# A change to a kernel

A Trainium2 kernel in raw Bass. Each change is traced through the code before it is run; then its result is given, and at the end why.

## The inputs

From the reference program:

~~~python
kernel_name = 'mk_xattn_seq_d2_seqx_r8_ae75f2'
~~~

The reference program's inputs, by name, type and shape:

~~~text
x: float32 [4, 256, 256]
ctx_2048: float32 [4, 256, 256]
mask_1x1xSxS2_fc1: float32 [1, 1, 256, 256]
mask_Bx1xSxS2_ff1: float32 [4, 1, 256, 256]
L0_xattn_ln1_s: float32 [256]
L0_xattn_ln1_b: float32 [256]
L0_xattn_w_qkv: float32 [256, 768]
L0_xattn_b_qkv: float32 [768]
L0_xattn_w_ao: float32 [256, 256]
L0_xattn_b_ao: float32 [256]
L0_xattn_ln2_s: float32 [256]
L0_xattn_ln2_b: float32 [256]
L0_xattn_w_q: float32 [256, 256]
L0_xattn_b_q: float32 [256]
L0_xattn_w_kv: float32 [256, 512]
L0_xattn_b_kv: float32 [512]
L0_xattn_w_co: float32 [256, 256]
L0_xattn_b_co: float32 [256]
L0_xattn_ln3_s: float32 [256]
L0_xattn_ln3_b: float32 [256]
L0_xattn_w1: float32 [256, 1024]
L0_xattn_b1: float32 [1024]
L0_xattn_w2: float32 [1024, 256]
L0_xattn_b2: float32 [256]
L1_xattn_ln1_scale: float32 [256]
L1_xattn_ln1_offset: float32 [256]
L1_xattn_wq1: float32 [256, 2048]
L1_xattn_bq1: float32 [2048]
L1_xattn_wk1: float32 [256, 2048]
L1_xattn_bk1: float32 [2048]
L1_xattn_wv1: float32 [256, 2048]
L1_xattn_bv1: float32 [2048]
L1_xattn_wo1: float32 [2048, 256]
L1_xattn_bo1: float32 [256]
L1_xattn_bias_k1: float32 [1, 1, 16, 128]
L1_xattn_bias_v1: float32 [1, 1, 16, 128]
L1_xattn_ln2_scale: float32 [256]
L1_xattn_ln2_offset: float32 [256]
L1_xattn_wq2: float32 [256, 2048]
L1_xattn_bq2: float32 [2048]
L1_xattn_wk2: float32 [256, 2048]
L1_xattn_bk2: float32 [2048]
L1_xattn_wv2: float32 [256, 2048]
L1_xattn_bv2: float32 [2048]
L1_xattn_wo2: float32 [2048, 256]
L1_xattn_bo2: float32 [256]
L1_xattn_bias_k2: float32 [1, 1, 16, 128]
L1_xattn_bias_v2: float32 [1, 1, 16, 128]
L1_xattn_ln_mlp_scale: float32 [256]
L1_xattn_ln_mlp_offset: float32 [256]
L1_xattn_w_fc1: float32 [256, 1024]
L1_xattn_b_fc1: float32 [1024]
L1_xattn_w_fc2: float32 [1024, 256]
L1_xattn_b_fc2: float32 [256]
~~~

## The kernel

This version passes the check below. Parts that the changes do not touch are left out, as marked.

~~~python
from contextlib import ExitStack
import concourse.bass as bass
import concourse.mybir as mybir
P = 128
B, S, D = 4, 256, 256
TOK = B * S
NT = TOK // P
KD = D // P
QT = S // P
H0, HD0 = 16, 16
H1, HD1 = 16, 128
FF = 1024
# ... lines 13 to 21 left out
SP = S + 2
# ... lines 23 to 32 left out
def build(nc, x_in, enc_in, mask_self, mask_cross, consts, vec_in, row_in, w_qkv_in, w_ao_in, w_q_in, w_kv_in,
          w_co_in, w1_in, w2_in, wf1_in, wf2_in, wqk_in, wv_in, wo_in, vb_in, out):
# ... lines 35 to 39 left out
    with ExitStack() as ctx:
        def sb(name, shape, dt=f32):
            return in_turn.enter_context(nc.sbuf_tensor(name, shape, dt))
        def sem(name):
            return ctx.enter_context(nc.semaphore(name))
        in_turn = ctx
        x_acc = sb("x_acc", [P, NT, D])
        encT = sb("encT", [P, KD, TOK], f32)
# ... lines 48 to 50 left out
        ident = const[:, 0:P]
        head_rows = [const[:, P + j:P + j + 1] for j in range(HG)]
        vec = sb("vec", [P, NVEC])
        row = sb("row", [1, len(ROWS), D])
        ones = sb("ones", [1, P])
        neg_half = sb("neg_half", [P, NT])
        zeros = sb("zeros", [P, 1])
        stats = sb("stats", [P, NT, 6])
        mean_var = sb("mean_var", [P, NT, 2])
        var_eps = sb("var_eps", [P, NT])
        rstd = sb("rstd", [P, NT])
        xn = sb("xn", [P, NT, D])
# ... lines 63 to 68 stand in the diff
        raw_vb = sb("raw_vb", [P, 2, 2 * HD1])
        bkh = sb("bkh", [P, PH * H1], f32r)
        bkl = sb("bkl", [P, PH * H1], f32r)
        in_turn = ExitStack()
        gelu_h = sb("gelu_h", [P, NF, CH], f32r)
        in_turn.close()
        in_turn = ctx
        ch = sb("ch", [P, 2, TOK], f32r)
        cl = sb("cl", [P, 2, TOK], f32r)
        first = ExitStack()
        in_turn = first
        w_qkv = sb("w_qkv", [P, KD, 3 * D])
        w_ao = sb("w_ao", [P, KD, D])
        w_q = sb("w_q", [P, KD, D])
        w_kv = sb("w_kv", [P, KD, 2 * D])
        w_co = sb("w_co", [P, KD, D])
# ... lines 85 to 91 left out
        msk_next, msk, pen = sb("msk_next", [P, QT, S]), sb("msk", [P, QT, S]), sb("pen", [P, QT, S])
# ... lines 93 to 107 left out
        w_down_h, w_down_l = sb("w_down_h", [P, NF, D], f32r), sb("w_down_l", [P, NF, D], f32r)
# ... lines 109 to 116 left out
        vh = sb("vh", [P, NT, 2 * HD1], f32r)
        vl = sb("vl", [P, NT, 2 * HD1], f32r)
        pr = [sb(f"pr{i}", [P, QT, S + 1]) for i in range(4)]
        wqk_h = [sb(f"wqk_h{i}", [P, 2, KD, HD1], f32r) for i in range(2)]
        wqk_l = [sb(f"wqk_l{i}", [P, 2, KD, HD1], f32r) for i in range(2)]
        wv_h = sb("wv_h", [P, KD, 2 * HD1], f32r)
        wv_l = sb("wv_l", [P, KD, 2 * HD1], f32r)
        wo_h = sb("wo_h", [P, 2, D], f32r)
        wo_l = sb("wo_l", [P, 2, D], f32r)
        v_bias = sb("v_bias", [P, 2 * HD1])
        vt = [sb(f"vt{i}", [P, 2, 2 * HD1]) for i in range(2)]
        mx = sb("mx", [P, 4, QT])
        nm = sb("nm", [P, 4, QT])
        sums = sb("sums", [P, 4, QT])
        rs = sb("rs", [P, 4, QT])
        pn = [sb(f"pn{i}", [P, QT, S]) for i in range(2)]
# ... lines 133 to 138 stand in the diff
        d_qk = [sem("d_qk0"), sem("d_qk1")]
        d_v, d_o, d_vb, d_out = sem("d_v"), sem("d_o"), sem("d_vb"), sem("d_out")
        init = sem("init")
        enc_mm, enc_ev = sem("enc_mm"), sem("enc_ev")
        enc_hi, enc_lo = sem("enc_hi"), sem("enc_lo")
        ln_st, ln_mv, ln_eps, ln_rstd, ln_xn = (sem(n) for n in ("ln_st", "ln_mv", "ln_eps", "ln_rstd", "ln_xn"))
        ln_mm, ln_ev = sem("ln_mm"), sem("ln_ev")
        h_hi, h_lo = sem("h_hi"), sem("h_lo")
        a_encb, a_mask = sem("a_encb"), sem("a_mask")
        a_qmm, a_qev, a_kmm, a_kev, a_vmm, a_vev = (sem(n) for n in ("a_qmm", "a_qev", "a_kmm", "a_kev", "a_vmm", "a_vev"))
        a_kp, a_s, a_t, a_u, a_p, a_rs, a_pn, a_tmm, a_tev, a_pv, a_cev = (sem(n) for n in (
            "a_kp", "a_s", "a_t", "a_u", "a_p", "a_rs", "a_pn", "a_tmm", "a_tev", "a_pv", "a_cev"))
        a_qhi, a_khi = sem("a_qhi"), sem("a_khi")
        a_zero = sem("a_zero")
        a_omm, a_x = sem("a_omm"), sem("a_x")
        m_up, m_gelu, m_ghi, m_glo, m_down, m_x = (sem(n) for n in ("m_up", "m_gelu", "m_ghi", "m_glo", "m_down", "m_x"))
        m_whi, m_wlo = sem("m_whi"), sem("m_wlo")
        w_qk, w_v, w_o, w_vb, kb = (sem(n) for n in ("w_qk", "w_v", "w_o", "w_vb", "kb"))
        g_mm, g_hi, g_lo = sem("g_mm"), sem("g_hi"), sem("g_lo")
        v_mm, v_t, v_hi, v_lo = sem("v_mm"), sem("v_t"), sem("v_hi"), sem("v_lo")
        s_mm, s_max, s_nm, s_exp, s_rs, s_pn = (sem(n) for n in ("s_mm", "s_max", "s_nm", "s_exp", "s_rs", "s_pn"))
        t_mm, t_hi, t_lo = sem("t_mm"), sem("t_hi"), sem("t_lo")
        pv_mm, c_hi, c_lo = sem("pv_mm"), sem("c_hi"), sem("c_lo")
        o_mm, o_x = sem("o_mm"), sem("o_x")
# ... lines 163 to 168 left out
        HALF = NT // 2
        def ln_l0(a, b):
            return (a, 2 * a, QT, 2 * b, 0)
        def ln_half(k, half):
            return (2 * B + 2 * k + half, 4 * B + NT * k + HALF * half, HALF, HALF * half, HALF * half)
        def before(a, kind, b):
            return (0, B - 1) if isinstance(a, int) and a == B else (kind, b - 1)
# ... lines 176 to 179 left out
        def held(eng, reg, value):
            if isinstance(value, int):
# ... lines 182 to 191 left out
                with eng.Fori(1, B - 1) as b:
                    attention(b + B, 1, b, False, (1, b + 1))
                attention(2 * B - 1, 1, B - 1, False, None)
            return loop
        def weight_part(i):
            if i < NF // 2:
                at = slice(i * 2 * P, (i + 1) * 2 * P)
                return tuple(w[:, :, at] for w in (w_up, w_up_h, w_up_l))
            at = slice(2 * i - NF, 2 * i - NF + 2)
            return tuple(w[:, at, :] for w in (w_down, w_down_h, w_down_l))
        block = ctx.enter_context(nc.Block())
# ... lines 203 to 213 stand in the diff
                for i in range(2):
                    if not first:
                        sp.wait_ge(w_qk, n * 4 + 2 * i - 2)
                    sp.dma_start(raw_qk[i][:, :, :, :], wqk_in[ds(n * 2 + i, 1)].rearrange(
                        "a p (c k m) -> p (a c) k m", c=2, k=KD)).then_inc(d_qk[i], 16)
                    if i == 0:
                        if not first:
                            sp.wait_ge(w_v, n * 2)
                        sp.dma_start(raw_v[:, :, :], wv_in[ds(n, 1)].rearrange(
                            "a p (k m) -> p (a k) m", k=KD)).then_inc(d_v, 16)
                        if not first:
                            sp.wait_ge(w_vb, n)
                        sp.dma_start(raw_vb[:, :, :], vb_in[ds(n, 1)].rearrange(
                            "a (c m) -> a c m", c=2).to_broadcast([P, 2, 2 * HD1])).then_inc(d_vb, 16)
                if not first:
                    sp.wait_ge(w_o, n * 2)
                sp.dma_start(raw_o[:, :, :], wo_in[ds(n, 1)].rearrange(
                    "a p (c m) -> p (a c) m", c=2)).then_inc(d_o, 16)
            load_pair(0, True)
            sp.wait_ge(a_mask, 2)
            sp.dma_start(msk_next[:, :, :], mask_cross[0:S, :].rearrange("(t p) k -> p t k", p=P)).then_inc(d_m, 16)
            with sp.Fori(1, B) as b:
                count = held(sp, count_reg, b * 2 + 2)
                sp.wait_ge(d_x, 16)
                sp.wait_ge(a_mask, count)
                sp.dma_start(msk_next[:, :, :], mask_cross[ds(b * S, S), :].rearrange(
                    "(t p) k -> p t k", p=P)).then_inc(d_m, 16)
            sp.wait_ge(m_wlo, NF)
            sp.dma_start(w_up[:, :, :], wf1_in.rearrange("(k p) n -> p k n", p=P)).then_inc(d_up2, 16)
            sp.dma_start(w_down[:, :, :], wf2_in.rearrange("(k p) n -> p k n", p=P)).then_inc(d_up2, 16)
            with sp.Fori(1, PH * PAIRS) as n:
                load_pair(n, False)
            for j in range(NT // 2):
                sp.wait_ge(m_x, NT // 2 + j + 1)
                sp.dma_start(out[2 * j * P:(2 * j + 2) * P, :].rearrange("(t p) d -> p t d", p=P),
                             x_acc[:, 2 * j:2 * j + 2, :]).then_inc(d_out, 16)
            sp.wait_ge(d_out, 16 * (NT // 2))
        @block.gpsimd
        def _(pool):
# ... lines 253 to 263 left out
            pool.tensor_scalar(bkh[:, :], vec[:, VEC["bias_k"]:VEC["bias_k"] + PH * H1], 1.0, 1.0,
                               ALU.mult, ALU.mult).then_inc(init, 1)
            pool.wait_ge(init, 4)
            pool.tensor_tensor(bkl[:, :], vec[:, VEC["bias_k"]:VEC["bias_k"] + PH * H1], bkh[:, :],
                               ALU.subtract).then_inc(init, 1)
            def layer_norm(call):
                c, t0, n, _, at = call
                count = held(pool, count_reg, t0 + n)
                pool.wait_ge(init, 3)
                pool.wait_ge(ln_mv, count)
                pool.tensor_scalar(var_eps[:, at:at + n], mean_var[:, at:at + n, 1], 1.0, EPS, ALU.mult,
# ... lines 275 to 281 stand in the diff
                    count = held(pool, count_reg, unit + 1)
                else:
                    count = None
                if isinstance(g, int) and g < 4:
                    used = None
                else:
                    used = held(pool, other_reg, g - 3)
                pool.wait_ge(init, 3)
                if count is not None:
                    pool.wait_ge(a_kev, count)
                if used is not None:
                    pool.wait_ge(a_s, used)
                for dst, src in ((kph, kxh), (kpl, kxl)):
                    pool.tensor_scalar(dst[h % 4][:, :], src[:, h // HG, :], head_rows[h % HG],
                                       -float(HD0) ** -0.5, ALU.mult, ALU.mult).then_inc(a_kp, 1)
            def normalise(g, h):
                count = held(pool, count_reg, g + 1)
                turned = None if isinstance(g, int) and g < 4 else held(pool, other_reg, g - 3)
# ... lines 300 to 306 left out
            def attention0(a, kind, b, first, next):
                g = a * H0
                if first:
                    layer_norm(ln_l0(0, 0))
                    key_rows(0, 0, 0)
                    key_rows(1, 1, 0)
                for s in range(H0):
                    if s + 2 < H0:
                        key_rows(g + s + 2, s + 2, a * 2 + (s + 2) // HG)
                    elif next is not None:
                        key_rows(g + s + 2, s + 2 - H0, a * 2 + 2)
                    if s >= 1:
                        normalise(g + s - 1, s - 1)
                    elif not first:
                        normalise(g - 1, H0 - 1)
# ... lines 322 to 327 stand in the diff
                        layer_norm(ln_half(0, 0))
                if next is None:
                    normalise(g + H0 - 1, H0 - 1)
            all_l0(attention0)(pool)
            def mlp_weights_lo(m, parts):
                for i in parts:
                    raw, hi, lo = weight_part(i)
                    pool.wait_ge(m_whi, NF * m + i + 1)
                    pool.tensor_tensor(lo, raw, hi, ALU.subtract).then_inc(m_wlo, 1)
            mlp_weights_lo(0, range(NF // 2))
            layer_norm(ln_half(0, 1))
            mlp_weights_lo(0, range(NF // 2, NF))
            pool.wait_ge(enc_hi, 1)
            pool.tensor_tensor(encTl[:, :, :], encT[:, :, :], encTh[:, :, :], ALU.subtract).then_inc(enc_lo, 1)
            layer_norm(ln_half(1, 0))
# ... lines 343 to 357 left out
            def key_bias(n, c, scores_done):
# ... lines 359 to 361 left out
                for dst, src in ((kh, bkh), (kl, bkl)):
                    pool.tensor_copy(dst[:, :, 2 * c:2 * c + 2, S:SP], src[:, ds(n * 2, 2)].unsqueeze(
# ... lines 364 to 377 left out
            def pair(n, first, last):
                for s in range(STEPS):
                    g = n * STEPS + s
                    if s >= 1 or not first:
                        norm(g - 1, (s - 1) % STEPS)
                    if s == 0:
                        key_bias(n, 1, g)
                    if s == 1 and not first:
                        value_lo(n, 1)
                    if s == 3:
                        value_lo(n, 2)
                    if not last:
                        if s == 2:
                            qk_lo(n + 1, 0)
                        if s == 4:
                            v_bias_(n + 1)
                            v_lo_(n + 1)
                    if s == 5:
                        o_lo_(n)
                        if not last:
                            key_bias(n + 1, 0, n * STEPS + 4)
                    if s == 6:
                        if not last:
                            qk_lo(n + 1, 1)
                        value_lo(n, 3)
                    if s == 7 and not last:
                        value_lo(n + 1, 0)
                if last:
                    norm(n * STEPS + STEPS - 1, STEPS - 1)
            with pool.Fori(0, PH) as ph:
                n0 = ph * PAIRS
# ... lines 409 to 411 left out
                layer_norm(ln_half(ph + 1, 1))
# ... lines 413 to 416 left out
                pair(n0, True, False)
                with pool.Fori(1, PAIRS - 1) as p:
                    pair(n0 + p, False, False)
                pair(n0 + (PAIRS - 1), False, True)
                layer_norm(ln_half(ph + 2, 0))
            mlp_weights_lo(1, range(NF // 2))
            layer_norm(ln_half(PH + 1, 1))
            mlp_weights_lo(1, range(NF // 2, NF))
        @block.scalar
        def _(act):
# ... lines 427 to 429 left out
            act.activation(v0[:, :, :, HD0:HD0 + P], zeros[:, 0:1].unsqueeze(2).unsqueeze(3).to_broadcast(
                [P, QT, H0, P]), ACT.Copy).then_inc(a_zero, 1)
            act.wait_ge(d_vec, 16)
            def ln_out(call, dst, banks, scale, offset):
                _, t0, n, _, at = call
                for j in range(n // 2):
# ... lines 436 to 442 left out
                    if dst is hT:
                        act.wait_ge(ln_ev, t0 + 2 * j + 2)
                        tokens = slice((at + 2 * j) * P, (at + 2 * j + 2) * P)
                        act.activation(hTh[:, :, tokens], hT[:, :, tokens], ACT.Copy).then_inc(h_hi, 1)
# ... lines 447 to 456 left out
            def vals(unit):
                u, m = unit
                act.wait_ge(a_vmm, u + 1)
                for t in range(QT):
                    act.activation(v0[:, t, m * HG:(m + 1) * HG, 0:HD0], bank[7 - m][:, t * P:(t + 1) * P].rearrange(
                        "p (h d) -> p h d", h=HG), ACT.Copy).then_inc(a_vev, 1)
# ... lines 463 to 467 left out
            def attention0(a, kind, b, first, next):
# ... lines 469 to 472 left out
                def pt(g, h):
                    act.wait_ge(a_tmm, g + 1)
                    if not (isinstance(g, int) and g < 2):
                        act.wait_ge(a_pv, g - 1)
                    act.activation(pt0[h % 2][:, :, :], bank[2 + h % 2][:, :], ACT.Copy).then_inc(a_tev, 1)
                if first:
                    normed(0, 0)
                    queries((0, 0), 0)
                    keys((0, 0), 0)
                    vals((0, 0))
                for s in range(H0):
                    if s >= TURN_LAG or not first:
                        pt(g + s - TURN_LAG, (s - TURN_LAG) % H0)
                    act.wait_ge(a_u, (g + s) * 2 + 2)
                    if not (isinstance(g, int) and g + s < 2):
                        act.wait_ge(a_pn, (g + s) * 2 - 2)
# ... lines 489 to 494 stand in the diff
                        keys((a * 2 + 1, 1), kind)
                    if s == 4:
                        vals((a * 2 + 1, 1))
                        if not first:
                            context((a * 2 - 1, 1), before(a, kind, b)[0])
                    if s == 7 and next is not None:
                        normed(a + 1, next[0])
                    if s == 9 and next is not None:
                        queries((a * 2 + 2, 0), next[0])
                    if s == 10 and next is not None:
                        keys((a * 2 + 2, 0), next[0])
                    if s == 12:
                        context((a * 2, 0), kind)
                        if next is not None:
                            vals((a * 2 + 2, 0))
                if next is None:
# ... lines 511 to 521 stand in the diff
                    if i == NF // 2:
                        ln_out(ln_half(call, 0), hT, (6, 7), scale, offset)
                    raw, hi, _ = weight_part(i)
                    act.activation(hi, raw, ACT.Copy).then_inc(m_whi, 1)
                for c in range(TOK // CH):
                    if c == 1:
                        ln_out(ln_half(call, c), hT, (6, 7), scale, offset)
                    for f in range(NF):
                        n = (2 * m + c) * NF + f
                        act.wait_ge(m_up, n + 1)
                        if n >= 2:
                            act.wait_ge(m_glo, n - 1)
# ... lines 534 to 536 left out
                        act.activation(gelu_h[:, f, :], gelu[f % 2][:, :], ACT.Copy).then_inc(m_ghi, 1)
# ... lines 538 to 555 left out
            def split_hi(hi, raw, loaded, count, s):
                act.wait_ge(loaded, count)
                act.activation(hi, raw, ACT.Copy).then_inc(s, 1)
# ... lines 559 to 567 left out
            def value_hi(n, j):
                act.wait_ge(v_t, PAST + n * 4 + j + 1)
                act.activation(vh[:, 2 * j:2 * j + 2, :], vt[j % 2][:, :, :], ACT.Copy).then_inc(v_hi, 1)
            def pt_hi(g, s):
                act.wait_ge(t_mm, PAST + g + 1)
                act.activation(pth[s % 2][:, :, :], bank[4][:, :], ACT.Copy).then_inc(t_hi, 1)
            def ctx_hi(g, s, n):
                hh, b = s % 2, s // 2
                count = held(act, count_reg, PAST + g + 1)
                act.wait_ge(d_vec, 16)
                act.wait_ge(pv_mm, count)
                act.activation(ch[:, hh, b * S:(b + 1) * S], bank[5][:, 0:S], ACT.Identity,
                               bias=col("bias_v", n * 2 + hh), scale=1.0).then_inc(c_hi, 1)
            def exps(g, s):
                act.wait_ge(s_nm, g + 1)
                for t in range(QT):
                    act.activation(pr[s % 4][:, t, :], bank[2 * (s % 2) + t][:, 0:S + 1], ACT.Exp,
                                   bias=nm[:, s % 4, t:t + 1], scale=float(HD1) ** -0.5,
                                   accum_out=sums[:, s % 4, t:t + 1]).then_inc(s_exp, 1)
            def normed_half(ph, half):
# ... lines 588 to 594 stand in the diff
                        proj_hi(n, s + 3)
                    elif s >= 5 and not last:
                        proj_hi(n + 1, s - 5)
                    elif s == 0 and not first:
                        proj_hi(n, 3)
                    if s >= 4:
                        ctx_hi(g - 4, s - 4, n)
                    elif not first:
                        ctx_hi(g - 4, s + 4, n - 1)
# ... lines 604 to 611 stand in the diff
                        v_weights(n + 1)
                    if s == 4:
                        o_weights(n)
                    if s == 5 and not last:
                        qk_weights(n + 1, 1, n * 8 + 8)
                    if s == 0 and not first:
                        value_hi(n, 1)
                    if s == 2:
                        value_hi(n, 2)
                    if s == 4:
                        value_hi(n, 3)
                    if s == 6 and not last:
                        value_hi(n + 1, 0)
            with act.Fori(0, PH) as ph:
                n0 = ph * PAIRS
                v_weights(n0)
# ... lines 628 to 641 stand in the diff
                pair(n, False, True)
                g = n * STEPS
                ctx_hi(g + 4, 4, n)
                pt_hi(g + 6, 0)
                ctx_hi(g + 5, 5, n)
                pt_hi(g + 7, 1)
                ctx_hi(g + 6, 6, n)
                ctx_hi(g + 7, 7, n)
            act.wait_ge(d_up2, 32)
            act.wait_ge(s_mm, PAST + PH * PAIRS * STEPS)
            mlp(PH + 1, 1, ACT.Gelu, lambda k: col("lnx_s", PH * 2 + k), lambda k: col("lnx_b", PH * 2 + k),
                lambda f: col("b_fc1", f))
        @block.vector
        def _(dve):
            count_reg = dve.alloc_register()
            other_reg = dve.alloc_register()
            start_counts(dve, v_t, c_lo, t_lo, g_lo, o_x)
            def ln_stats(call):
                c, t0, n, x0, at = call
                for t in range(n):
                    dve.bn_stats(stats[:, at + t, :], x_acc[:, ds(x0 + t, 1), :].rearrange(
# ... lines 663 to 669 stand in the diff
                c, t0, n, x0, at = call
                dve.wait_ge(ln_rstd, c + 1)
                if not (isinstance(c, int) and c == 0):
                    dve.wait_ge(ln_mm, t0 // 2 if n == QT or (isinstance(c, int) and c == 2 * B) else
                                (t0 - HALF) // 2)
                for t in range(n):
                    dve.tensor_scalar(xn[:, at + t, :], x_acc[:, ds(x0 + t, 1), :].rearrange("p a d -> p (a d)"),
                                      mean_var[:, at + t, 0:1], rstd[:, at + t:at + t + 1], ALU.subtract,
                                      ALU.mult).then_inc(ln_xn, 1)
            def layer_norm(call):
                ln_stats(call)
                ln_rows(call)
# ... lines 682 to 691 left out
            def take_mask(i, a):
                if i > 0:
                    loaded = held(dve, count_reg, i * 16 + 16)
                    used = held(dve, other_reg, a * (2 * H0))
                    dve.wait_ge(d_x, 16)
                    dve.wait_ge(a_u, used)
                    dve.wait_ge(d_m, loaded)
                else:
                    dve.wait_ge(d_m, 16)
                dve.tensor_copy(msk[:, :, :], msk_next[:, :, :]).then_inc(a_mask, 1)
                dve.tensor_scalar(pen[:, :, :], msk_next[:, :, :], -MASKED, MASKED, ALU.mult,
                                  ALU.add).then_inc(a_mask, 1)
                dve.wait_ge(a_mask, i * 2 + 2)
            def add_out0(a, b):
                dve.wait_ge(a_omm, a + 1)
                xs = x_acc[:, ds(b * QT, QT), :]
# ... lines 708 to 711 left out
            def attention0(a, kind, b, first, next):
                if first:
                    layer_norm(ln_l0(0, 0))
# ... lines 715 to 719 left out
                for s in range(H0):
# ... lines 721 to 729 left out
                    dve.wait_ge(a_s, g + 1)
                    dve.tensor_tensor(tm[s % 2][:, :, :].rearrange("p t k -> p (t k)"), bank[s % 2][:, :],
                                      msk[:, :, :].rearrange("p t k -> p (t k)"), ALU.mult).then_inc(a_t, 1)
                    count = held(dve, count_reg, g + 1)
                    used = None if isinstance(g, int) and g < 2 else held(dve, other_reg, g * 2 - 2)
                    dve.wait_ge(a_mask, 2)
                    if used is not None:
                        dve.wait_ge(a_p, used)
                    dve.wait_ge(a_t, count)
                    for t in range(QT):
                        dve.tensor_tensor_reduce(um[s % 2][:, t, :], tm[s % 2][:, t, :], pen[:, t, :], 1.0,
# ... lines 741 to 746 stand in the diff
                            dve.wait_ge(d_x, 16)
                            dve.wait_ge(a_x, count)
                        ln_stats(ln_l0(a + 1, next[1]))
                    if s == 6 and next is not None:
                        ln_rows(ln_l0(a + 1, next[1]))
                    if s == 4 and next is None:
                        dve.wait_ge(a_x, a - 1)
                        ln_stats(ln_half(0, 0))
                    if s == 6 and next is None:
                        ln_rows(ln_half(0, 0))
                    if s == 7 and not first:
                        add_out0(a - 1, before(a, kind, b)[1])
                if next is None:
# ... lines 760 to 769 stand in the diff
                    dve.wait_ge(h_hi, 4 * call + 2 * half + j + 1)
                    at = slice((2 * half + j) * S, (2 * half + j + 1) * S)
                    dve.tensor_tensor(hTl[:, :, at], hT[:, :, at], hTh[:, :, at], ALU.subtract).then_inc(h_lo, 1)
            def mlp(call, m):
                ln_stats(ln_half(call, 1))
                if m == 0:
                    dve.tensor_copy(encTh[:, :, :], encT[:, :, :]).then_inc(enc_hi, 1)
                hT_lo(call, 0)
                for c in range(TOK // CH):
                    for f in range(NF):
                        n = (2 * m + c) * NF + f
                        if c == 0 and f == 3:
                            ln_rows(ln_half(call, 1))
                        if c == 1 and f == 5 and m == 0:
                            ln_rows(ln_half(1, 0))
# ... lines 785 to 789 left out
                    for j in range(2):
                        g = 2 * (2 * m + c) + j
                        dve.wait_ge(m_down, g + 1)
                        xs = x_acc[:, 4 * c + 2 * j:4 * c + 2 * j + 2, :]
                        dve.tensor_tensor(xs, xs, bank[4 + j][:, :].rearrange("p (t d) -> p t d", t=2),
                                          ALU.add).then_inc(m_x, 1)
                    if c == 0 and m == 0:
                        dve.wait_ge(m_x, 2)
                        ln_stats(ln_half(1, 0))
            mlp(0, 0)
            dve.wait_ge(m_x, NT // 2)
# ... lines 801 to 839 left out
            def add_out(n, j):
                dve.wait_ge(o_mm, PAST + n * 4 + j + 1)
                xs = x_acc[:, 2 * j:2 * j + 2, :]
                dve.tensor_tensor(xs, xs, bank[7][:, :].rearrange("p (t d) -> p t d", t=2),
                                  ALU.add).then_inc(o_x, 1)
            def pair(n, first, last, ph=None):
                for s in range(STEPS):
                    g = n * STEPS + s
                    if s >= 1 or not first:
                        row_recip(g - 1, (s - 1) % 4)
                    if 1 <= s <= 4:
                        proj_lo(n, s + 3)
                    elif s >= 5 and not last:
                        proj_lo(n + 1, s - 5)
                    elif s == 0 and not first:
                        proj_lo(n, 3)
                    row_max(g, s)
                    if s == 0 and first:
                        hT_lo(ph + 1, 1)
                    if s >= 4:
                        ctx_lo(g - 4, s - 4, n)
                    elif not first:
                        ctx_lo(g - 4, s + 4, n - 1)
                    if s >= 2 or not first:
                        pt_lo(g - 2, s % 2)
                    if s in (1, 3):
                        values(n, 2 + s // 2)
                    elif s in (5, 7) and not last:
                        values(n + 1, s // 2 - 2)
                    elif s in (0, 2, 4) and not first:
                        add_out(n - 1, 1 + s // 2)
                    elif s == 6:
                        add_out(n, 0)
            with dve.Fori(0, PH) as ph:
                n0 = ph * PAIRS
                ln_stats(ln_half(ph + 1, 1))
                values(n0, 0)
                proj_lo(n0, 0)
                ln_rows(ln_half(ph + 1, 1))
                values(n0, 1)
                hT_lo(ph + 1, 0)
# ... lines 881 to 883 left out
                pair(n0, True, False, ph)
                with dve.Fori(1, PAIRS - 1) as p:
                    pair(n0 + p, False, False)
                n = n0 + (PAIRS - 1)
                pair(n, False, True)
# ... lines 889 to 897 left out
                dve.wait_ge(d_x, 16)
                dve.wait_ge(o_x, whole)
                ln_stats(ln_half(ph + 2, 0))
                add_out(n, 2)
                ctx_lo(g + 7, 7, n)
                ln_rows(ln_half(ph + 2, 0))
                add_out(n, 3)
                dve.wait_ge(o_x, PAST + (n0 + PAIRS) * 4)
            mlp(PH + 1, 1)
        @block.tensor
        def _(pe):
            count_reg = pe.alloc_register()
# ... lines 910 to 916 stand in the diff
                return pe.matmul(dst, lh, rl, start=False, stop=stop)
            def transposes(src, j, bk, signal):
                for k in range(KD):
                    for t in range(2):
# ... lines 921 to 930 stand in the diff
                    pe.wait_ge(ln_xn, t0 + 2 * j + 2)
                    transposes(xn, at // 2 + j, banks[j], ln_mm)
            def mm_bias(dst, r, first=True):
                pe.matmul(dst, ones[0:1, :], row[0:1, ds(r, 1), :].rearrange("p a d -> p (a d)"),
                          start=first, stop=False)
            def source(kind):
                return ((w_qkv, D, 2 * D, hb), (w_kv, 0, D, encb))[kind]
            def queries(unit, kind):
                u, m = unit
                wq = (w_qkv, w_q)[kind]
                for k in range(KD):
# ... lines 942 to 944 left out
            def keys(unit, kind):
                u, m = unit
                w, koff, _, src = source(kind)
                for k in range(KD):
                    last = pe.matmul(bank[6 + m][:, 0:S], w[:, k, koff + m * P:koff + (m + 1) * P], src[:, k, :],
                                     start=(k == 0), stop=(k == KD - 1))
                last.then_inc(a_kmm, 1)
            def vals(unit, kind):
                u, m = unit
                w, _, voff, src = source(kind)
                for t in range(QT):
                    for k in range(KD):
                        last = pe.matmul(bank[7 - m][:, t * P:(t + 1) * P], src[:, k, t * P:(t + 1) * P],
                                         w[:, k, voff + m * P:voff + (m + 1) * P], start=(k == 0), stop=(k == KD - 1))
                last.then_inc(a_vmm, 1)
            def scores0(a, s):
# ... lines 961 to 964 left out
                if not (isinstance(g, int) and g < 2):
# ... lines 966 to 970 left out
            def turn0(g, h):
                pe.wait_ge(a_pn, g * 2 + 2)
                if not (isinstance(g, int) and g < 2):
# ... lines 974 to 979 left out
            def pv0(a, h):
                g, m, j = a * H0 + h, h // HG, h % HG
                if j == 0:
                    pe.wait_ge(a_vev, a * 4 + 2 * m + 2)
                    if not (isinstance(a, int) and a == 0):
# ... lines 985 to 993 left out
            def out0(a, kind, t):
                if t == 0:
                    pe.wait_ge(a_cev, a * 2 + 2)
                    if not (isinstance(a, int) and a == 0):
                        pe.wait_ge(a_x, a)
                mm_bias(bank[7][:, t * D:(t + 1) * D], kind)
                for k in range(KD):
                    last = pe.matmul(bank[7][:, t * D:(t + 1) * D], ct0[:, k, t * P:(t + 1) * P],
                                     (w_ao, w_co)[kind][:, k, :], start=False, stop=(k == KD - 1))
                if t == QT - 1:
                    last.then_inc(a_omm, 1)
            def attention0(a, kind, b, first, next):
# ... lines 1006 to 1016 stand in the diff
                    elif not first:
                        turn0(a * H0 + s - TURN_LAG, s - TURN_LAG + H0)
                    if s >= PV_LAG:
# ... lines 1020 to 1025 stand in the diff
                        pe.wait_ge(a_vev, a * 4 + 2)
                        keys((a * 2 + 1, 1), kind)
                    if s == 3:
                        pe.wait_ge(a_qev, a * 2 + 2)
                        vals((a * 2 + 1, 1), kind)
                    if s == 5:
                        pe.wait_ge(a_kev, a * 2 + 2)
                    if s in (5, 6) and not first:
                        out0(a - 1, before(a, kind, b)[0], s - 5)
                    if next is not None:
                        if s == 7:
                            pe.wait_ge(a_vev, a * 4 + 4)
                            layer_norm(ln_l0(a + 1, 0), (6,))
# ... lines 1039 to 1042 left out
                            queries((a * 2 + 2, 0), next[0])
                        if s == 10:
                            if next[0] == 1:
                                pe.wait_ge(a_encb, a - (B - 2))
                            keys((a * 2 + 2, 0), next[0])
                        if s == 12:
                            pe.wait_ge(a_qev, a * 2 + 3)
                            vals((a * 2 + 2, 0), next[0])
                if next is None:
                    for s in range(H0, H0 + PV_LAG):
                        if s - TURN_LAG < H0:
                            turn0(a * H0 + s - TURN_LAG, s - TURN_LAG)
# ... lines 1055 to 1061 stand in the diff
            all_l0(attention0)(pe)
            def mlp(call, m, bias_row):
                layer_norm(ln_half(call, 0), (6, 7))
                for c in range(TOK // CH):
                    pe.wait_ge(h_lo, 4 * call + 2 * c + 2)
                    for f in range(NF):
                        n = (2 * m + c) * NF + f
                        if c > 0 or f >= 4:
                            pe.wait_ge(m_gelu, n - 3)
                        if c == 0 and f % 2 == 0:
                            pe.wait_ge(m_wlo, NF * m + f // 2 + 1)
                        at = slice(f * P, (f + 1) * P)
# ... lines 1074 to 1078 left out
                    if c == 0:
                        layer_norm(ln_half(call, 1), (6, 7))
                        pe.wait_ge(m_wlo, NF * m + NF)
                    for j in range(2):
                        if c > 0:
                            pe.wait_ge(m_x, 2 * (2 * m + c) + j - 1)
                        for t in range(2):
                            dst = bank[4 + j][:, t * D:(t + 1) * D]
# ... lines 1087 to 1139 left out
            def attn_out(n, j, free, count, bias_row=None):
# ... lines 1141 to 1145 left out
                for t in range(2):
                    at = (2 * j + t) * P
                    dst = bank[7][:, t * D:(t + 1) * D]
# ... lines 1149 to 1154 left out
            def pair(n, first, last, bias_row=None, halves_split=None):
# ... lines 1156 to 1198 left out
                        pe.wait_ge(g_lo, PAST + n * 8 + 4 + s)
                        proj(n, 4 + s)
                    elif not last:
                        if s % 2 == 0:
                            pe.wait_ge(w_qk, n * 4 + s + 2)
                        pe.wait_ge(g_lo, PAST + n * 8 + 4 + s)
                        proj(n + 1, s - 4)
                    if s >= 3:
                        pv(g - 3, s - 3, n)
                    elif not first:
                        pv(g - 3, s + 5, n - 1)
# ... lines 1210 to 1221 stand in the diff
                proj(n0, 2, 5)
                pe.wait_ge(h_lo, ph * 4 + 6)
                proj(n0, 1, 4)
                pe.wait_ge(g_lo, PAST + n0 * 8 + 1)
                proj(n0, 3)
                pe.wait_ge(g_lo, PAST + n0 * 8 + 2)
                pe.wait_ge(v_t, PAST + n0 * 4 + 2)
                layer_norm(ln_half(ph + 1, 1), (7, 5))
                pair(n0, True, False, halves_split=ph * 4 + 8)
                with pe.Fori(1, PAIRS - 1) as p:
                    pair(n0 + p, False, False)
                n = n0 + (PAIRS - 1)
                pair(n, False, True, ph + 3)
# ... lines 1235 to 1238 left out
                attn_out(n, 1, o_x, n * 4 + 1, ph + 3)
                pv(g + 6, 6, n)
                attn_out(n, 2, o_x, n * 4 + 2, ph + 3)
                pv(g + 7, 7, n)
                attn_out(n, 3, o_x, n * 4 + 3, ph + 3)
            pe.wait_ge(o_x, PAST + PH * PAIRS * 4)
            mlp(PH + 1, 1, 5)
def kernel(**inputs):
# ... lines 1247 to 1256 left out
    packs = {
        "ln1_s": L0["ln1_s"], "ln1_b": L0["ln1_b"], "bq_s": bqkv[:D], "bk_s": bqkv[D:2 * D], "bv_s": bqkv[2 * D:],
        "ln2_s": L0["ln2_s"], "ln2_b": L0["ln2_b"], "bq_c": L0["b_q"], "bk_c": bkv[:D], "bv_c": bkv[D:],
# ... lines 1260 to 1277 left out
    wo = _np.stack([L1[f"wo{i}"].reshape(PAIRS, 2, HD1, D).transpose(0, 2, 1, 3) for i in (1, 2)])
    wo = wo.reshape(PH * PAIRS, P, 2 * D)
    vb = _np.stack([_np.stack([L1[f"bv{i}"].reshape(PAIRS, 2 * HD1), L1[f"bias_v{i}"].reshape(PAIRS, 2 * HD1)],
                              axis=1) for i in (1, 2)]).reshape(PH * PAIRS, 4 * HD1)
    feeds = {
        "x": a["x"].reshape(TOK, D), "enc": a["ctx_2048"].reshape(TOK, D),
        "mask_self": a["mask_1x1xSxS2_fc1"].reshape(S, S), "mask_cross": a["mask_Bx1xSxS2_ff1"].reshape(B * S, S),
        "consts": consts, "vec": vec, "row": row,
        "w_qkv": L0["w_qkv"], "w_ao": L0["w_ao"], "w_q": L0["w_q"], "w_kv": L0["w_kv"], "w_co": L0["w_co"],
# ... lines 1287 to 1295 left out
    out = nc.dram_tensor("out_x", (TOK, D), _mybir.dt.float32, kind="ExternalOutput").ap()
    build(nc, *args, out)
    r = _run(nc, [arrays], core_ids=[0])
    return r.results[0]["out_x"].reshape(B, S, D)
~~~

## The check

Each version is built for the chip and then run in the instruction-level simulator with its race detector on. The run must end, and the outputs must be finite and agree with the reference within bounds. A version can fail by a data race, a semaphore race, a deadlock, NaN or inf, wrong values, a read of memory that it has not written, or a refusal by the build. The simulator fills memory that was never written with NaN and refuses most reads of bytes that still belong to an earlier tile.

## Change 1, to the kernel above

~~~diff
--- before.py
+++ after.py
@@ -63,6 +63,7 @@
         w_up = sb("w_up", [P, KD, FF])
         w_down = sb("w_down", [P, NF, D])
         hT = sb("hT", [P, KD, TOK])
+        enc_tok = hT[:, :, :].rearrange("p k (h n) -> p (k h) n", n=D)
         raw_qk = [sb(f"raw_qk{i}", [P, 2, KD, HD1]) for i in range(2)]
         raw_v = sb("raw_v", [P, KD, 2 * HD1])
         raw_o = sb("raw_o", [P, 2, D])
@@ -133,6 +134,8 @@
         pth = [sb(f"pth{i}", [P, QT, S], f32r) for i in range(2)]
         ptl = [sb(f"ptl{i}", [P, QT, S], f32r) for i in range(2)]
         bank = [ctx.enter_context(nc.psum_tensor(f"bank{i}", [P, CH], f32)) for i in range(8)]
+        d_wqkv = sem("d_wqkv")
+        d_x0 = sem("d_x0")
         d_x, d_enc, d_const, d_vec, d_row = sem("d_x"), sem("d_enc"), sem("d_const"), sem("d_vec"), sem("d_row")
         d_m, d_w0, d_up = sem("d_m"), sem("d_w0"), sem("d_up")
         d_up2 = sem("d_up2")
@@ -203,11 +206,14 @@
         @block.sync
         def _(sp):
             count_reg = sp.alloc_register()
-            sp.dma_start(x_acc[:, :, :], x_in.rearrange("(t p) d -> p t d", p=P)).then_inc(d_x, 16)
-            sp.dma_start(xn[:, :, :], enc_in.rearrange("(t p) d -> p t d", p=P)).then_inc(d_enc, 16)
-            for wt, src in ((w_qkv, w_qkv_in), (w_ao, w_ao_in), (w_q, w_q_in), (w_kv, w_kv_in), (w_co, w_co_in)):
+            x_tiles = x_in.rearrange("(t p) d -> p t d", p=P)
+            sp.dma_start(x_acc[:, 0:QT, :], x_tiles[:, 0:QT, :]).then_inc(d_x0, 16)
+            sp.dma_start(w_qkv[:, :, :], w_qkv_in.rearrange("(k p) n -> p k n", p=P)).then_inc(d_wqkv, 16)
+            sp.dma_start(msk_next[:, :, :], mask_self.rearrange("(t p) k -> p t k", p=P)).then_inc(d_m, 16)
+            sp.dma_start(x_acc[:, QT:NT, :], x_tiles[:, QT:NT, :]).then_inc(d_x, 16)
+            sp.dma_start(enc_tok, enc_in.rearrange("(t p) d -> p t d", p=P)).then_inc(d_enc, 16)
+            for wt, src in ((w_ao, w_ao_in), (w_q, w_q_in), (w_kv, w_kv_in), (w_co, w_co_in)):
                 sp.dma_start(wt[:, :, :], src.rearrange("(k p) n -> p k n", p=P)).then_inc(d_w0, 16)
-            sp.dma_start(msk_next[:, :, :], mask_self.rearrange("(t p) k -> p t k", p=P)).then_inc(d_m, 16)
             sp.dma_start(w_up[:, :, :], w1_in.rearrange("(k p) n -> p k n", p=P)).then_inc(d_up, 16)
             sp.dma_start(w_down[:, :, :], w2_in.rearrange("(k p) n -> p k n", p=P)).then_inc(d_up, 16)
             def load_pair(n, first):
@@ -275,7 +281,6 @@
                                    ALU.add).then_inc(ln_eps, 1)
                 pool.wait_ge(ln_eps, c + 1)
                 pool.tensor_tensor(rstd[:, at:at + n], var_eps[:, at:at + n], neg_half[:, 0:n], ALU.pow).then_inc(ln_rstd, 1)
-            pool.wait_ge(enc_ev, 2 * NT // 2)
             pool.wait_ge(d_const, 16)
             def key_rows(g, h, unit):
                 if h % HG == 0:
@@ -322,6 +327,7 @@
                     if s == 5 and next is not None:
                         layer_norm(ln_l0(a + 1, 0))
                         if next[0] == 1:
+                            pool.wait_ge(enc_ev, NT)
                             pool.wait_ge(a_vmm, a * 2 + 2)
                             pool.tensor_copy(encb[:, :, :], encT[:, :, ds(next[1] * S, S)]).then_inc(a_encb, 1)
                     if s == 5 and next is None:
@@ -489,6 +495,11 @@
                     for t in range(QT):
                         act.activation(p0[s % 2][:, t, :], um[s % 2][:, t, :], ACT.Exp, bias=umin[:, s % 2, t:t + 1],
                                        scale=-1.0, accum_out=psum0[:, s % 4, t:t + 1]).then_inc(a_p, 1)
+                    if first and s < NT // 2:
+                        act.wait_ge(enc_mm, s + 1)
+                        for k in range(KD):
+                            act.activation(encT[:, k, 2 * s * P:(2 * s + 2) * P], bank[5][:, k * S:(k + 1) * S],
+                                           ACT.Copy).then_inc(enc_ev, 1)
                     if s == 1:
                         queries((a * 2 + 1, 1), kind)
                     if s == 2:
@@ -511,11 +522,6 @@
                     for s in range(TURN_LAG):
                         pt(g + H0 + s - TURN_LAG, H0 + s - TURN_LAG)
                     context((a * 2 + 1, 1), kind)
-            for j in range(NT // 2):
-                act.wait_ge(enc_mm, j + 1)
-                for k in range(KD):
-                    act.activation(encT[:, k, 2 * j * P:(2 * j + 2) * P], bank[j % 2][:, k * S:(k + 1) * S],
-                                   ACT.Copy).then_inc(enc_ev, 1)
             all_l0(attention0)(act)
             def mlp(call, m, func, scale, offset, bias):
                 for i in range(NF):
@@ -588,7 +594,7 @@
                 call = ln_half(ph + 1, half)
                 ln_out(call, hT, ((2, 3), (7, 5))[half], lambda k: col("lnx_s", ph * 2 + k),
                        lambda k: col("lnx_b", ph * 2 + k))
-            def pair(n, first, last, ph=None):
+            def pair(n, first, last):
                 for s in range(STEPS):
                     g = n * STEPS + s
                     if 1 <= s <= 4:
@@ -604,8 +610,6 @@
                     if s >= 2 or not first:
                         pt_hi(g - 2, s % 2)
                     exps(g, s)
-                    if s == 0 and first:
-                        normed_half(ph, 1)
                     if s == 1 and not last:
                         qk_weights(n + 1, 0, n * 8 + 6)
                     if s == 3 and not last:
@@ -628,14 +632,15 @@
                 qk_weights(n0, 0, n0 * 8)
                 act.wait_ge(w_qk, n0 * 4 + 2)
                 qk_weights(n0, 1, n0 * 8)
+                normed_half(ph, 0)
                 value_hi(n0, 0)
                 proj_hi(n0, 0)
-                normed_half(ph, 0)
                 value_hi(n0, 1)
                 proj_hi(n0, 2, 1, 5)
                 proj_hi(n0, 1, 2, 4)
                 proj_hi(n0, 3)
-                pair(n0, True, False, ph)
+                normed_half(ph, 1)
+                pair(n0, True, False)
                 with act.Fori(1, PAIRS - 1) as p:
                     pair(n0 + p, False, False)
                 n = n0 + (PAIRS - 1)
@@ -663,7 +668,7 @@
                         "p a d -> p (a d)")).then_inc(ln_st, 1)
                 for t in range(n):
                     count = held(dve, count_reg, t0 + t + 1)
-                    dve.wait_ge(d_x, 16)
+                    dve.wait_ge(d_x0, 16)
                     dve.wait_ge(ln_st, count)
                     dve.bn_aggr(mean_var[:, at + t, :], stats[:, at + t, :]).then_inc(ln_mv, 1)
             def ln_rows(call):
@@ -741,6 +746,8 @@
                                                  3.0e38, ALU.add, ALU.min, umin[:, s % 2, t:t + 1]).then_inc(a_u, 1)
                     if s >= 1 or not first:
                         row_sums(g - 1, (s - 1) % H0)
+                    if s == 4 and first:
+                        dve.wait_ge(d_x, 16)
                     if s == 4 and next is not None:
                         if next[0] == 1:
                             count = held(dve, count_reg, a - 2)
@@ -760,10 +767,9 @@
                     row_sums(a * H0 + H0 - 1, H0 - 1)
                     add_out0(a, b)
                     dve.wait_ge(a_x, a + 1)
-            dve.wait_ge(d_x, 16)
+            dve.wait_ge(d_x0, 16)
             dve.wait_ge(d_vec, 16)
             dve.wait_ge(d_const, 16)
-            dve.wait_ge(enc_mm, NT // 2)
             all_l0(attention0)(dve)
             def hT_lo(call, half):
                 for j in range(2):
@@ -910,7 +916,6 @@
             other_reg = pe.alloc_register()
             start_counts(pe, s_mm, g_mm, v_mm, o_mm, pv_mm, t_mm)
             pe.wait_ge(d_const, 16)
-            pe.wait_ge(d_enc, 16)
             def mm3(dst, lh, ll, rh, rl, start, stop):
                 pe.matmul(dst, lh, rh, start=start, stop=False)
                 pe.matmul(dst, ll, rh, start=False, stop=False)
@@ -921,10 +926,6 @@
                         last = pe.transpose(bank[bk][:, k * S + t * P:k * S + (t + 1) * P],
                                             src[:, 2 * j + t, k * P:(k + 1) * P], ident)
                 last.then_inc(signal, 1)
-            for j in range(NT // 2):
-                if j >= 2:
-                    pe.wait_ge(enc_ev, 2 * (j - 1))
-                transposes(xn, j, j % 2, enc_mm)
             def layer_norm(call, banks):
                 _, t0, n, _, at = call
                 for j in range(n // 2):
@@ -1006,11 +1007,14 @@
                 if first:
                     layer_norm(ln_l0(0, 0), (6,))
                     pe.wait_ge(ln_ev, 2)
+                    pe.wait_ge(d_wqkv, 16)
                     queries((0, 0), 0)
                     keys((0, 0), 0)
                     pe.wait_ge(a_qev, 1)
                     vals((0, 0), 0)
                 for s in range(H0):
+                    if isinstance(a, int) and a == 0 and s == 4:
+                        pe.wait_ge(d_w0, 4 * 16)
                     scores0(a, s)
                     if s >= TURN_LAG:
                         turn0(a * H0 + s - TURN_LAG, s - TURN_LAG)
@@ -1020,6 +1024,12 @@
                         pv0(a, s - PV_LAG)
                     elif not first:
                         pv0(a - 1, s - PV_LAG + H0)
+                    if first and s < NT // 2:
+                        if s == 0:
+                            pe.wait_ge(d_enc, 16)
+                        else:
+                            pe.wait_ge(enc_ev, 2 * s)
+                        transposes(enc_tok, s, 5, enc_mm)
                     if s == 1:
                         queries((a * 2 + 1, 1), kind)
                     if s == 2:
@@ -1055,7 +1065,6 @@
                         pv0(a, s - PV_LAG)
                     for t in range(QT):
                         out0(a, kind, t)
-            pe.wait_ge(d_w0, 5 * 16)
             pe.wait_ge(d_row, 16)
             pe.wait_ge(init, 3)
             pe.wait_ge(a_zero, 1)
@@ -1210,12 +1219,12 @@
             pe.wait_ge(enc_lo, 1)
             with pe.Fori(0, PH) as ph:
                 n0 = ph * PAIRS
+                layer_norm(ln_half(ph + 1, 0), (2, 3))
                 pe.wait_ge(w_v, n0 * 2 + 2)
                 values(n0, 0, o_x, n0 * 4)
                 pe.wait_ge(w_qk, n0 * 4 + 2)
                 pe.wait_ge(g_lo, PAST + n0 * 8)
                 proj(n0, 0)
-                layer_norm(ln_half(ph + 1, 0), (2, 3))
                 values(n0, 1, v_t, n0 * 4 + 1)
                 pe.wait_ge(w_qk, n0 * 4 + 4)
                 pe.wait_ge(m_x, 4)
~~~

### Trace

1. Hunks in order.
- `enc_tok`: a view of `hT`.
- New semaphores `d_wqkv` and `d_x0`.
- SP: x is split into tiles 0:2 (`d_x0`) and 2:8 (`d_x`), `w_qkv` gets its own semaphore, the mask load moves up, enc goes to `enc_tok` instead of `xn`, and `d_w0` now covers four loads.
- Pool: the `enc_ev` wait moves from the start to just before the `encb` copy.
- ACT: the encT evacuation moves into the steps of the first attention and reads bank 5.
- ACT layer 1: `normed_half(ph, 0)` goes before `value_hi(n0, 0)`, `normed_half(ph, 1)` before `pair`, and `pair` loses `ph`.
- DVE: `bn_aggr` and the start wait on `d_x0`, `d_x` is awaited at s == 4, and the `enc_mm` wait is gone.
- PE: the enc transposes go into bank 5 at s = 0..3, with new waits on `d_wqkv` and `d_w0`; `layer_norm(ln_half(ph + 1, 0), (2, 3))` moves to the loop top.

2. Is the `enc_tok` view legal? `hT` is [128, 2, 1024] fp32. With n = 256, h = 4, so (k h) = 8 tiles of 256. The step over h is 256 and 4 × 256 = 1024 is the step over k, so the merge is one regular dimension. The shape [128, 8, 256] equals that of enc's view. Partitions stay in dim 0. `src[:, 2 * j + t, k * P:(k + 1) * P]` reaches tile 7, columns 128:256, which is in bounds. No space is added.

3. Who else touches the bytes of `hT` early? Layer 0 uses `hb`; the first printed writer of `hT` is `ln_out(ln_half(call, 0), hT, ...)` in ACT's `mlp`. ACT has by then passed `act.wait_ge(enc_mm, s + 1)` at s = 3, so all four groups of transposes have finished reading. The read itself follows `pe.wait_ge(d_enc, 16)` at s = 0. `xn` no longer carries enc, so the dropped DVE wait on `enc_mm` protected nothing that remains: `ln_rows` now overwrites no pending source.

4. x split. DVE's first `bn_stats` reads tiles 0 and 1 after the start wait on `d_x0` ≥ 16. Who guards tiles 2 and 3? `if s == 4 and first: dve.wait_ge(d_x, 16)` stands right before `ln_stats(ln_l0(a + 1, next[1]))` in the first attention. All later DVE reads of `x_acc` follow that wait in the same stream. `add_out0(0)` runs at s = 7 of a = 1, after both. Each of the two semaphores has one DMA, so 16 means all landed.

5. Weights. `w_qkv` is first read by `queries((0, 0), 0)`, now after `d_wqkv` ≥ 16. The other four loads sum to 64, and PE waits `4 * 16` at a == 0, s == 4. The work before it, s = 0..3, calls `queries`, `keys`, `vals` with kind 0, which select `w_qkv`. `w_ao` is first read in `out0(0, ...)` at a = 1, s = 5. Waiting for the full sum avoids an ambiguous intermediate count. The mask DMA is still the only `d_m` source until SP passes `a_mask` ≥ 2.

6. Does the interleaving of enc transposes lock up? Trip s = 0: PE issues `scores0(0)`, then transposes(0), giving `enc_mm` 1. ACT waits `a_u` ≥ 2 (from score 0), does the exps, then `enc_mm` ≥ 1, two copies, `enc_ev` 2. Trip s = 1: PE issues the second score, waits `enc_ev` ≥ 2, transposes, and only then `queries((1, 1))`; ACT evacuates before it calls its own `queries`. Same order on both sides. Trip s = 3: PE waits `enc_ev` ≥ 6, which ACT's s = 2 gives before its `keys`. Any `turn0` or `pv0` of a step precedes PE's enc wait, and ACT's `pt` for that step needs only that `turn0`. `turn0` needs `a_pn` from Pool, whose chain goes back to exps of earlier steps, not to enc. Total `enc_ev` is 4 × 2 = 8 = NT, what Pool awaits. No cycle.

7. Is bank 5 free at s = 0..3 of the first attention? Printed users: scores banks 0 and 1, `pt` banks 2 and 3, keys 6 + m, vals 7 − m, out 7, the layer norm 6. `queries` and `pv0` have their destinations left out. The wait on `a_qev` before `vals` points to queries sharing the vals bank. `pv0` probably uses 4 and 5 for its two head groups; the mapping is unseen. If group 1 holds bank 5, its first write comes at s = 8 + PV_LAG, after ACT's `enc_ev` 8 in FIFO order, before later `a_tev`. Reuse among the transposes themselves is closed by `pe.wait_ge(enc_ev, 2 * s)`. A reverse mapping would collide, but no printed line shows it.

8. encT readers. Pool copies `encb` after `enc_ev` ≥ 8, issued at a = 3, s = 5, long after ACT's copies. DVE's `encTh` copy in `mlp(0, 0)` follows many ACT-signalled steps beyond s = 3, and the Trainium skill says ScalarE's queue is strict FIFO. `encTl` waits `enc_hi`.

9. Layer 1, PE moved `layer_norm(..., (2, 3))`, which has no bank wait of its own. At ph = 0, banks 2 and 3 were last read by gelu; the second half's down matmuls stand earlier on PE and depend on the completed gelu splits. At ph = 1, the last readers are `exps` and `row_max` of step 7. `ln_xn` for this half comes from `ln_rows(ln_half(ph + 2, 0))`, placed after `ctx_lo(g + 7, 7, n)`, which follows ACT's last context, after its exps. So the wait on `ln_xn` carries both readers.

10. Order on ACT: `normed_half(ph, 0)` needs `ln_mm`, now PE's first act in the loop, and PE waits there only for DVE's `ln_rows`, done in the previous stage. Then `value_hi(n0, 0)` follows `values(n0, 0)`. For half 1, PE's `layer_norm(..., (7, 5))` waits `g_lo` + 2 and `v_t` + 2; ACT has issued proj 0, 2, 1, 3 and `value_hi` 0 and 1 before it blocks. DVE reaches `values(n0, 1)` and `hT_lo(ph + 1, 0)` without needing exps. `hT_lo(ph + 1, 1)` sits after `row_max(g, 0)`, later than the signal, so it is only earlier satisfied. The hT halves written earlier have their old readers behind PE's `ln_mm` and past `h_lo` waits. Some of DVE's lines 881 to 883 are left out.

11. Weighing: every moved read has a wait with a matching count, and no cycle appeared. The riskiest new access is the transposes into bank 5 amid the attention; `pe.wait_ge(enc_ev, 2 * s)` closes the reuse, with the `pv0` bank mapping as the residual doubt. A pass is expected.

Verdict before the run: it passes the check (chance of passing: 82 in 100).

### Result

The version passed the check.

## Why change 1 passed

A near version failed with a semaphore race:

~~~text
SemaphoreRace: PE (I-6779) waits for semaphore $107 d_w0 >= 16, which can be met by SP (I-54) (incremented it to 16) and also by SP (I-61) (incremented it to 80): on hardware the wait may pass after either.
~~~

From that version to this one:

~~~diff
--- before.py
+++ after.py
@@ -135,4 +135,5 @@
         ptl = [sb(f"ptl{i}", [P, QT, S], f32r) for i in range(2)]
         bank = [ctx.enter_context(nc.psum_tensor(f"bank{i}", [P, CH], f32)) for i in range(8)]
+        d_wqkv = sem("d_wqkv")
         d_x0 = sem("d_x0")
         d_x, d_enc, d_const, d_vec, d_row = sem("d_x"), sem("d_enc"), sem("d_const"), sem("d_vec"), sem("d_row")
@@ -208,5 +209,5 @@
             x_tiles = x_in.rearrange("(t p) d -> p t d", p=P)
             sp.dma_start(x_acc[:, 0:QT, :], x_tiles[:, 0:QT, :]).then_inc(d_x0, 16)
-            sp.dma_start(w_qkv[:, :, :], w_qkv_in.rearrange("(k p) n -> p k n", p=P)).then_inc(d_w0, 16)
+            sp.dma_start(w_qkv[:, :, :], w_qkv_in.rearrange("(k p) n -> p k n", p=P)).then_inc(d_wqkv, 16)
             sp.dma_start(msk_next[:, :, :], mask_self.rearrange("(t p) k -> p t k", p=P)).then_inc(d_m, 16)
             sp.dma_start(x_acc[:, QT:NT, :], x_tiles[:, QT:NT, :]).then_inc(d_x, 16)
@@ -1007,5 +1008,5 @@
                     layer_norm(ln_l0(0, 0), (6,))
                     pe.wait_ge(ln_ev, 2)
-                    pe.wait_ge(d_w0, 16)
+                    pe.wait_ge(d_wqkv, 16)
                     queries((0, 0), 0)
                     keys((0, 0), 0)
@@ -1014,5 +1015,5 @@
                 for s in range(H0):
                     if isinstance(a, int) and a == 0 and s == 4:
-                        pe.wait_ge(d_w0, 5 * 16)
+                        pe.wait_ge(d_w0, 4 * 16)
                     scores0(a, s)
                     if s >= TURN_LAG:
~~~

The change lets the first queries start once `w_qkv` has landed, before the other weights. That is where it could most easily break: five weight loads issued with no wait between them (three other loads stand after the first), and an early wait on only the first. Here `w_qkv` increments its own semaphore, `.then_inc(d_wqkv, 16)`, and PE waits `pe.wait_ge(d_wqkv, 16)` before `queries((0, 0), 0)`. One DMA feeds that semaphore, so 16 can only mean that `w_qkv` is in SBUF. The other four loads share `d_w0`, and PE asks for their whole sum, `pe.wait_ge(d_w0, 4 * 16)`, at s == 4.

In the near version all five loads incremented `d_w0`, and PE waited `pe.wait_ge(d_w0, 16)`. The message says that this wait can be met by SP (I-54), which brought the count to 16, and by SP (I-61), which brought it to 80 = 5 × 16. I-54 is likely the `w_qkv` load and I-61 the last of the five. The rule comes from the message, and the Trainium skill's DMA page agrees: with DMAs in flight on one semaphore, early engine completions of a later one can fill the count. On a chip the queries could then read stale `w_qkv` (not run).

The trace in hindsight. The forecast was right. Step 5 decided it: `d_wqkv` has one DMA, and `d_w0` is awaited only at its full 64, with "Waiting for the full sum avoids an ambiguous intermediate count"; the near version's message confirms that reason. Step 11 ranked the bank 5 transposes as riskiest, whereas the near failure lay in the weight semaphore; the verdict is unaffected. Step 7 rested on a guess, "`pv0` probably uses 4 and 5", and on the left-out destination of `queries`; the pass settles, for the simulator, that no conflict arises in bank 5. Step 10 left DVE's omitted lines open; the pass shows no deadlock there in the simulator.

To carry over. When a change makes one of several DMAs on a shared semaphore awaited early, check that the early wait has a semaphore fed by that DMA alone, or that each increment the wait does not count is ordered after the wait or after the increments it counts, and that the wait for the rest asks for their exact new sum.
